# A change to a kernel

A Trainium2 kernel in raw Bass for eight cores. Each change is traced through the code before it is run; then its result is given, and at the end why.

## The inputs

From the reference program:

~~~python
kernel_name = 'mk_sandwich_d1_jaxref_1024_ff3187'
def setup_inputs(seed: int = 0):
    np.random.seed(seed)
    _w = jnp.asarray
    def _L0_attn_setup():
        import jax, jax.numpy as jnp
        import numpy as np
        B, S, H, HS, BLK = (4, 4096, 16, 1024, 64)
        D = HS // H
        key = jax.random.key(seed)
        ks = jax.random.split(key, 7)
        s = np.float32(1.0 / np.sqrt(HS))
        return {'hidden_states': jax.random.normal(ks[0], (B, S, HS), jnp.float32), 'Wq': jax.random.normal(ks[1], (HS, HS), jnp.float32) * s, 'bq': jax.random.normal(ks[2], (HS,), jnp.float32) * s, 'Wk': jax.random.normal(ks[3], (HS, HS), jnp.float32) * s, 'bk': jax.random.normal(ks[4], (HS,), jnp.float32) * s, 'Wv': jax.random.normal(ks[5], (HS, HS), jnp.float32) * s, 'bv': jax.random.normal(ks[6], (HS,), jnp.float32) * s}
    _L0_attn_in = _L0_attn_setup()
    def _L0_ffn_setup():
        import jax, jax.numpy as jnp
        import numpy as np
        DIM = 1024
        HIDDEN = 3072
        SCALE = 1.0 / 127.0
        def _dequant(w_int, dtype):
            return w_int.astype(dtype) * jnp.asarray(SCALE, dtype)
        key = jax.random.key(seed)
        k_x, k_g, k_u, k_d = jax.random.split(key, 4)
        x = jax.random.normal(k_x, (4, 2048, DIM), dtype=jnp.float32)
        w_gate = jax.random.randint(k_g, (HIDDEN, DIM), -127, 128, dtype=jnp.int32)
        w_up = jax.random.randint(k_u, (HIDDEN, DIM), -127, 128, dtype=jnp.int32)
        w_down = jax.random.randint(k_d, (DIM, HIDDEN), -127, 128, dtype=jnp.int32)
        return {'x': x, 'w_gate': w_gate, 'w_up': w_up, 'w_down': w_down}
    _L0_ffn_in = _L0_ffn_setup()
    _d = {
        "L0_attn_hidden_states": _L0_attn_in["hidden_states"],
        "L0_attn_Wq": _L0_attn_in["Wq"],
        "L0_attn_bq": _L0_attn_in["bq"],
        "L0_attn_Wk": _L0_attn_in["Wk"],
        "L0_attn_bk": _L0_attn_in["bk"],
        "L0_attn_Wv": _L0_attn_in["Wv"],
        "L0_attn_bv": _L0_attn_in["bv"],
        "L0_ffn_w_gate": _L0_ffn_in["w_gate"],
        "L0_ffn_w_up": _L0_ffn_in["w_up"],
        "L0_ffn_w_down": _L0_ffn_in["w_down"],
    }
    _x0 = _d["L0_attn_hidden_states"]
    _d["L0_attn_hidden_states"] = jax.random.normal(jax.random.fold_in(jax.random.key(seed), 1), (8, 4096, 1024), dtype=_x0.dtype)
    del _x0
    return _d
~~~

## The kernel

This version passes the check below. Lines that stand in the diff are not repeated here, as marked.

~~~python
import numpy as np
import concourse.bass as bass
import concourse.mybir as mybir
from concourse.bass_utils import run_bass_kernel_spmd
F32 = mybir.dt.float32
BF16 = mybir.dt.bfloat16
I32 = mybir.dt.int32
AF = mybir.ActivationFunctionType
ALU = mybir.AluOpType
S = 4096
DM = 1024
H = 16
FF = 3072
NT = S // 128
NCH = S // 512
NU = 8
NHC = FF // 128
QSCALE = 0.125
DQ = float(np.float32(1.0 / 127.0))
# ... lines 20 to 26 stand in the diff
        self.e, self.sem, self.n, self.seen = e, sem, 0, {}
    def sig(self, instr):
        instr.then_inc(self.sem, 1)
        self.n += 1
        return self.sem, self.n
    def need(self, *tokens):
        for t in tokens:
            if t is not None and self.seen.get(id(t[0]), 0) < t[1]:
                self.e.wait_ge(t[0], t[1])
                self.seen[id(t[0])] = t[1]
class Dma:
    def __init__(self, nc, name):
        self.sem, self.n = nc.alloc_semaphore(name), 0
    def sig(self, instr):
        instr.then_inc(self.sem, 16)
        self.n += 16
        return self.sem, self.n
def build_nc():
    nc = bass.Bass("TRN2", target_bir_lowering=False)
    def dram_in(name, shape, dtype):
        return nc.dram_tensor(name, shape, dtype, kind="ExternalInput").ap()
    x_in = dram_in("x_in", [S, DM], F32)
    wq_d = dram_in("wq", [NU, 128, 1024], F32)
    wk_d = dram_in("wk", [NU, 128, 1024], F32)
    wv_d = dram_in("wv", [2, 128, 4096], F32)
    bq_d = dram_in("bq", [128, NU], F32)
    bk_d = dram_in("bk", [128, NU], F32)
    bv_d = dram_in("bv", [1, DM], F32)
    wgT_d = dram_in("wgT", [NHC, 128, 1024], I32)
    wuT_d = dram_in("wuT", [NHC, 128, 1024], I32)
    wdT_d = dram_in("wdT", [NHC, 128, 1024], I32)
    out_d = nc.dram_tensor("out", [S, DM], F32, kind="ExternalOutput").ap()
    attn_d = nc.dram_tensor("attn_d", [S, DM], F32, kind="Internal").ap()
    x1_d = nc.dram_tensor("x1_d", [S, DM], F32, kind="Internal").ap()
    wgb_d = nc.dram_tensor("wgb_d", [NHC, 128, 1024], BF16, kind="Internal").ap()
    wub_d = nc.dram_tensor("wub_d", [NHC, 128, 1024], BF16, kind="Internal").ap()
    wdb_d = nc.dram_tensor("wdb_d", [NHC, 128, 1024], BF16, kind="Internal").ap()
    te, dv, ac, po, sy = nc.tensor, nc.vector, nc.scalar, nc.gpsimd, nc.sync
    TE = Eng(te, nc.alloc_semaphore("s_te"))
    DV = Eng(dv, nc.alloc_semaphore("s_dv"))
    AC = Eng(ac, nc.alloc_semaphore("s_ac"))
    PO = Eng(po, nc.alloc_semaphore("s_po"))
    SY = Eng(sy, None)
    base = (nc.sbuf_base + 31) // 32 * 32
# ... lines 71 to 93 stand in the diff
    hsw = at("hsw", PQ, NHC * 512, BF16)
    x2T = at("x2T", TOP, 2 * 4096, BF16)
# ... lines 96 to 114 stand in the diff
    tok = {}
    def stats(k, src, scale):
        st, mv = st_(k), mv_(k)
        dv.bn_stats(st[:, 0:6], src[:, 0:512])
        DV.need(DV.sig(dv.bn_stats(st[:, 6:12], src[:, 512:1024])))
        DV.need(DV.sig(dv.bn_aggr(mv, st)))
        t = DV.sig(dv.tensor_scalar(sc_(k, 0), mv[:, 1:2], scale, EPS, ALU.mult, ALU.add))
        PO.need(t, tok["mhalf"])
        return PO.sig(po.tensor_tensor(sc_(k, 1), sc_(k, 0), mhalf, ALU.pow))
    def normalise(k, out, src):
        return DV.sig(dv.tensor_scalar(out, src, mv_(k)[:, 0:1], sc_(k, 1),
# ... lines 126 to 133 stand in the diff
        SY.need(tok.get(("xn", t - 3)))
        tok["x", t] = d_x[t % 3].sig(sy.dma_start(
            xst[:, (t % 3) * DM:(t % 3 + 1) * DM], x_in[t * 128:(t + 1) * 128, :]))
# ... lines 137 to 171 stand in the diff
        rot_n[0] += 1
        TE.need(rot_free[b])
        return b, rot[:, b * 512:(b + 1) * 512]
# ... lines 175 to 191 stand in the diff
            ac.activation(kg[:, u * 128:(u + 1) * 128], bank[:, 0:128], AF.Identity,
                          bias=bk[:, u:u + 1], scale=1.0)
# ... lines 194 to 333 stand in the diff
                               p_unit(c, u, 0)[:, h, j * 128:(j + 1) * 128],
                               start=(j == 0), stop=(j == 3))
        t_g = TE.sig(mm)
        g = gacc[0:65, u * 256:(u + 1) * 256]
        DV.need(t_g, tok.get(("g", c - 1, u)))
        if c == 0:
# ... lines 340 to 350 stand in the diff
            mm = te.transpose(tb[:, i * 66:i * 66 + 65], blk, ident[0:65, 0:65])
        t_t = TE.sig(mm)
        par = as_n[0] % 2
        as_n[0] += 1
        rz = rzs[par]
        DV.need(t_t, tok.get(("as", par)), tok.get(("ns", par)))
# ... lines 357 to 378 stand in the diff
    d_at, d_xt2 = Dma(nc, "d_at"), [Dma(nc, "d_xt2%d" % i) for i in range(4)]
    d_xx = [Dma(nc, "d_xx%d" % i) for i in range(2)]
    d_xs = [Dma(nc, "d_xs%d" % i) for i in range(2)]
    def ln_load(i):
        t = tiles[i]
        SY.need(*tok["attn", t // 4])
        SY.need(tok.get(("x1", i - 1)), tok.get(("xfree", i - 2)), tok.get(("x1st", i - 2)))
        tok["at", i] = d_at.sig(sy.dma_start(attn[:], attn_d[t * 128:(t + 1) * 128, :]))
        tok["xx", i] = d_xx[i % 2].sig(sy.dma_start(
            xx[:, (i % 2) * DM:(i % 2 + 1) * DM], x_in[t * 128:(t + 1) * 128, :]))
    def ln_b(i):
        DV.need(tok["at", i])
        tok["r1", i] = stats(0, attn, 1.0)
    def ln_c(i):
        t = tiles[i]
        xs = xx[:, (i % 2) * DM:(i % 2 + 1) * DM]
        DV.need(tok["r1", i], tok["xx", i])
        DV.need(normalise(0, attn[:], attn[:]))
        tok["x1", i] = DV.sig(dv.tensor_add(xs, xs, attn[:]))
        PO.need(tok["x1", i])
        tok["x1st", i] = d_xs[i % 2].sig(po.dma_start(x1_d[t * 128:(t + 1) * 128, :], xs))
    def ln_d(i):
        DV.need(tok["x1", i])
        tok["r2", i] = stats(1, xx[:, (i % 2) * DM:(i % 2 + 1) * DM], 1.0)
    def ln_e(i):
        n, j = i // 4, i % 4
        DV.need(tok["r2", i], tok.get(("x2T", i - 1)))
        tok["xfree", i] = normalise(1, xn2[:], xx[:, (i % 2) * DM:(i % 2 + 1) * DM])
        SY.need(tok["xfree", i], tok.get(("gu", n - 2)))
        if n == 1:
            SY.need(tok["gdone"])
        tok["x2T", i] = d_xt2[j].sig(sy.dma_start_transpose(
            x2T[:, (n % 2) * 4096:(n % 2 + 1) * 4096].rearrange(
                "p (d k) -> p d k", d=8)[:, :, j * 128:(j + 1) * 128], xn2[:]))
# ... lines 413 to 489 stand in the diff
        ys = yp[:, (i % 2) * 1024:(i % 2 + 1) * 1024]
        SY.need(tok.get(("out", i - 1)), tok["x1st", i])
        t_x1 = d_xr.sig(sy.dma_start(x1r[:], x1_d[t * 128:(t + 1) * 128, :]))
        DV.need(tok["y", i])
        DV.need(stats(2, ys, S2 * S2))
        DV.need(DV.sig(dv.tensor_scalar(sc_(2, 2), sc_(2, 1), S2, None, ALU.mult)))
        AC.need(DV.sig(dv.scalar_tensor_tensor(sc_(2, 3), mv_(2)[:, 0:1], -1.0, sc_(2, 2),
                                               ALU.mult, ALU.mult)))
        t_n = AC.sig(ac.activation(ys, ys, AF.Identity, bias=sc_(2, 3), scale=sc_(2, 2)))
        DV.need(t_n, t_x1)
# ... lines 500 to 539 stand in the diff
                                   wd_sb[:, hc * DM + half * 512:hc * DM + (half + 1) * 512],
                                   start=(hc == 0), stop=(hc == NHC - 1))
            tok["y", i] = TE.sig(mm)
            y_tail(i)
    SY.need(tok["out", NT - 1])
    return nc
def kernel(L0_attn_hidden_states, L0_attn_Wq, L0_attn_bq, L0_attn_Wk, L0_attn_bk,
           L0_attn_Wv, L0_attn_bv, L0_ffn_w_gate, L0_ffn_w_up, L0_ffn_w_down):
    def rows(w, n):
        w = np.asarray(w).reshape(n, 128, -1, 128)
        return np.ascontiguousarray(w.transpose(0, 3, 2, 1)).reshape(n, 128, -1)
    x = np.roll(np.asarray(L0_attn_hidden_states), 64, axis=1)
    shared = {
        "wq": rows(L0_attn_Wq, 8), "wk": rows(L0_attn_Wk, 8),
        "wv": np.ascontiguousarray(np.asarray(L0_attn_Wv).reshape(2, 512, 8, 128).transpose(
            0, 3, 2, 1)).reshape(2, 128, 4096),
        "bq": np.ascontiguousarray(np.asarray(L0_attn_bq).reshape(8, 128).T),
        "bk": np.ascontiguousarray(np.asarray(L0_attn_bk).reshape(8, 128).T),
        "bv": np.ascontiguousarray(np.asarray(L0_attn_bv)).reshape(1, DM),
        "wgT": rows(L0_ffn_w_gate, 24), "wuT": rows(L0_ffn_w_up, 24),
        "wdT": np.ascontiguousarray(np.asarray(L0_ffn_w_down).T).reshape(24, 128, 1024),
    }
    nc = build_nc()
    in_maps = [{"x_in": np.ascontiguousarray(x[b]), **shared} for b in range(8)]
    res = run_bass_kernel_spmd(nc, in_maps, core_ids=list(range(8)))
    return np.stack([np.roll(res.results[b]["out"], -64, axis=0) for b in range(8)], axis=0)
~~~

## The check

Each version is built for the chip and then run in the instruction-level simulator with its race detector on. The run must end, and the outputs must be finite and agree with the reference within bounds. A version can fail by a data race, a semaphore race, a deadlock, NaN or inf, wrong values, a read of memory that it has not written, or a refusal by the build. The simulator fills memory that was never written with NaN and refuses most reads of bytes that still belong to an earlier tile.

## Change 1, to the kernel above

~~~diff
--- before.py
+++ after.py
@@ -20,7 +20,10 @@
 S2 = DQ * DQ
 EPS = 1e-5
 VW = H * 65
-BAND = [(2, 0, 0, 0, 3), (2, 192, 1, 1, 4), (3, 0, 2, 3, 4), (3, 256, 3, 5, 3)]
+BAND = [(2, 0, 0, 0, 3), (2, 192, 1, 1, 4), (2, 448, -1, 0, 1),
+        (3, 0, 2, 3, 4), (3, 256, 3, 5, 3), (3, 448, 4, 7, 1)]
+MASKS = [(2, 0, 128, 0), (2, 64, 192, 1), (2, 0, 384, 1), (2, 0, 448, -1),
+         (3, 64, 0, 2), (3, 0, 192, 2), (3, 64, 256, 3), (3, 64, 448, 4)]
 WQKV, MID, KV, PQ, TOP = 0, 49152, 98304, 147456, 172032
 class Eng:
     def __init__(self, e, sem):
@@ -71,23 +74,22 @@
     def at(name, off, cols, dtype):
         return nc.alloc_sbuf_tensor_at(name, [128, cols], dtype, offset=base + off)
     wk_sb = at("wk_sb", WQKV, 8192, BF16)
-    wq_sb = at("wq_sb", WQKV + 16384, 8192, BF16)
-    wv_sb = at("wv_sb", WQKV + 32768, 8192, BF16)
-    xT = at("xT", MID, 2 * 4096, BF16)
+    wv_sb = at("wv_sb", WQKV + 16384, 8192, BF16)
+    wq_sb = at("wq_sb", WQKV + 32768, 8192, BF16)
+    xTs = [at("xT%d" % i, MID + o, 4096, BF16) for i, o in enumerate((0, 32768, 8192))]
     xst = at("xst", MID + 16384, 3 * DM, F32)
     xn = at("xn", MID + 28672, 2 * DM, BF16)
-    bv_rep = at("bv_rep", MID + 32768, DM, F32)
-    qt0 = at("qt0", MID + 36864, 4096, BF16)
+    bv_rep = at("bv_rep", MID + 40960, DM, F32)
     qg = at("qg", MID + 45056, 1024, BF16)
     kg = at("kg", MID + 47104, 1024, BF16)
     kt = at("kt", KV, 3 * 4096, BF16)
     v_sb = at("v_sb", KV + 24576, 11 * VW, BF16)
+    gctx = at("gctx", KV + 16384, 2048, BF16)
     pb = at("pb", PQ, 2 * 4096, BF16)
-    qt1 = at("qt1", PQ + 16384, 4096, BF16)
+    qb = at("qb", PQ + 16384, 2 * 512, BF16)
     gacc = at("gacc", TOP + 8192, 2048, F32)
     ctxT = at("ctxT", TOP + 30720, 2048, BF16)
     ast = at("ast", TOP + 34816, 2 * 512, F32)
-    qts = (qt0, qt1)
     wg_sb = at("wg_sb", WQKV, NHC * 1024, BF16)
     wu_sb = at("wu_sb", MID, NHC * 1024, BF16)
     wd_sb = at("wd_sb", KV, NHC * 1024, BF16)
@@ -96,19 +98,19 @@
     xx = at("xx", TOP + 16384, 2 * DM, F32)
     attn = at("attn", TOP + 24576, DM, F32)
     xn2 = at("xn2", TOP + 28672, DM, BF16)
-    x1r = at("x1r", TOP + 30720, DM, F32)
-    sgb = at("sgb", TOP + 34816, 2 * 512, BF16)
+    sgb = at("sgb", TOP + 30720, 2 * 512, BF16)
+    x1r = at("x1r", TOP + 34816, DM, F32)
     ident = at("ident_sb", TOP + 38912, 128, BF16)
-    small = at("small", TOP + 39168, 128, F32)
+    small = at("small", TOP + 39168, 160, F32)
     bqs, bk = small[:, 0:8], small[:, 8:16]
     mhalf = small[:, 16:17]
-    rzs = small[:, 17:33], small[:, 106:122]
+    rzs = small[:, 17:33], small[:, 33:49]
     def st_(k):
-        return small[:, 34 + k * 12:46 + k * 12]
+        return small[:, 49 + k * 12:61 + k * 12]
     def mv_(k):
-        return small[:, 82 + k * 2:84 + k * 2]
+        return small[:, 109 + k * 2:111 + k * 2]
     def sc_(k, i):
-        return small[:, 90 + k * 4 + i:91 + k * 4 + i]
+        return small[:, 119 + k * 4 + i:120 + k * 4 + i]
     ps = nc.alloc_psum_tensor("ps", [128, 8 * 512], F32)
     rot, pc, psS = ps[:, 0:1024], ps[:, 1024:2048], ps[:, 2048:4096]
     gp, upp, yp = ps[:, 0:1024], ps[:, 1024:2048], ps[:, 2048:4096]
@@ -126,8 +128,10 @@
                                        ALU.subtract, ALU.mult))
     d_x = [Dma(nc, "d_x%d" % i) for i in range(3)]
     d_xt = [Dma(nc, "d_xt%d" % i) for i in range(4)]
-    d_w = [Dma(nc, "d_w%d" % i) for i in range(NU)]
-    d_wv, d_small, d_pc = Dma(nc, "d_wv"), Dma(nc, "d_small"), Dma(nc, "d_pc")
+    d_wk = [Dma(nc, "d_wk%d" % i) for i in range(4)]
+    d_wq = [Dma(nc, "d_wq%d" % i) for i in range(4)]
+    d_wv = [Dma(nc, "d_wv%d" % i) for i in range(2)]
+    d_small, d_pc = Dma(nc, "d_small"), Dma(nc, "d_pc")
     d_bv = Dma(nc, "d_bv")
     d_as = [Dma(nc, "d_as%d" % i) for i in range(2)]
     def x_load(t):
@@ -137,35 +141,48 @@
     tok["mhalf"] = DV.sig(dv.memset(mhalf, -0.5))
     for t in range(3):
         x_load(t)
-    for u in range(NU):
-        d_w[u].sig(po.dma_start(wk_sb[:, u * 1024:(u + 1) * 1024], wk_d[u]))
-        tok["w", u] = d_w[u].sig(po.dma_start(wq_sb[:, u * 1024:(u + 1) * 1024], wq_d[u]))
+    PO.need(PO.sig(po.memset(ident[:], 1.0)))
+    tok["id"] = PO.sig(po.affine_select(ident[:], ident[:], [[-1, 128]], ALU.is_equal, 0.0,
+                                        base=0, channel_multiplier=1))
     for n in range(2):
-        tok["wv"] = d_wv.sig(po.dma_start(wv_sb[:, n * 4096:(n + 1) * 4096], wv_d[n]))
+        tok["wv", n] = d_wv[n].sig(po.dma_start(wv_sb[:, n * 4096:(n + 1) * 4096], wv_d[n]))
+    for name, d_w, w_sb, w_d in (("wk", d_wk, wk_sb, wk_d), ("wq", d_wq, wq_sb, wq_d)):
+        for i in range(4):
+            tok[name, i] = d_w[i].sig(po.dma_start(
+                w_sb[:, i * 2048:(i + 1) * 2048].rearrange("p (u e) -> p u e", u=2),
+                w_d[2 * i:2 * i + 2].rearrange("u p e -> p u e")))
+    tok["ones"] = PO.sig(po.memset(v_sb[:, 64:11 * VW:65], 1.0))
     d_small.sig(ac.dma_start(bqs, bq_d))
     t_small = d_small.sig(ac.dma_start(bk, bk_d))
     tok["bv"] = d_bv.sig(ac.dma_start(bv_rep[:], bv_d.to_broadcast([128, DM])))
     DV.need(t_small)
     tok["bqs"] = DV.sig(dv.tensor_scalar(bqs, bqs, QSCALE, None, ALU.mult))
-    PO.need(PO.sig(po.memset(ident[:], 1.0)))
-    tok["id"] = PO.sig(po.affine_select(ident[:], ident[:], [[-1, 128]], ALU.is_equal, 0.0,
-                                        base=0, channel_multiplier=1))
-    tok["ones"] = PO.sig(po.memset(v_sb[:, 64:11 * VW:65], 1.0))
     def ln1_a(t):
         DV.need(tok["x", t])
-        tok["r0", t] = stats(3, xst[:, (t % 3) * DM:(t % 3 + 1) * DM], 1.0)
+        tok["r0", t] = stats(3 + t % 2, xst[:, (t % 3) * DM:(t % 3 + 1) * DM], 1.0)
     def ln1_b(t):
-        c, j = t // 4, t % 4
-        DV.need(tok["r0", t], tok.get(("xT", t - 2)))
-        tok["xn", t] = normalise(3, xn[:, (t % 2) * DM:(t % 2 + 1) * DM],
+        DV.need(tok["r0", t], tok.get(("xTr", t - 2)))
+        tok["xn", t] = normalise(3 + t % 2, xn[:, (t % 2) * DM:(t % 2 + 1) * DM],
                                  xst[:, (t % 3) * DM:(t % 3 + 1) * DM])
         if t + 3 < NT:
             x_load(t + 3)
-        SY.need(tok["xn", t], tok.get(("qkv", c - 2)))
-        tok["xT", t] = d_xt[j].sig(sy.dma_start_transpose(
-            xT[:, (c % 2) * 4096:(c % 2 + 1) * 4096].rearrange(
-                "p (d k) -> p d k", d=8)[:, :, j * 128:(j + 1) * 128],
-            xn[:, (t % 2) * DM:(t % 2 + 1) * DM]))
+    def xT_tile(t):
+        return xTs[t // 4 % 3].rearrange("p (d k) -> p d k", d=8)[
+            :, :, t % 4 * 128:(t % 4 + 1) * 128]
+    def xT_dma(t):
+        SY.need(tok["xn", t], tok.get(("qmm", t // 4 - 3)))
+        tok["xT", t] = tok["xTr", t] = d_xt[t % 4].sig(sy.dma_start_transpose(
+            xT_tile(t), xn[:, (t % 2) * DM:(t % 2 + 1) * DM]))
+    def xT_pe(t):
+        bank = psS[:, (t % 4) * 512:(t % 4 + 1) * 512].bitcast(BF16)
+        TE.need(tok["xn", t], tok["id"], tok.get(("xT", t - 4)))
+        for d in range(8):
+            mm = te.transpose(bank[:, d * 128:(d + 1) * 128],
+                              xn[:, (t % 2) * DM + d * 128:(t % 2) * DM + (d + 1) * 128], ident[:])
+        tok["xTr", t] = t_t = TE.sig(mm)
+        AC.need(t_t)
+        tok["xT", t] = AC.sig(ac.activation(
+            xT_tile(t), bank.rearrange("p (d k) -> p d k", d=8), AF.Identity))
     rot_free, rot_n = [None, None], [0]
     def rot_bank():
         b = rot_n[0] % 2
@@ -175,17 +192,19 @@
     def v_slot(t):
         return 10 if t == 0 else (t - 1) % 10
     def xT_sl(c, dc, lo, w):
-        o = (c % 2) * 4096 + dc * 512 + lo
-        return xT[:, o:o + w]
-    def qk_group(c, u, w_sb):
+        return xTs[c % 3][:, dc * 512 + lo:dc * 512 + lo + w]
+    def q_buf(c, u):
+        o = (c * NU + u) % 2 * 512
+        return qb[:, o:o + 512]
+    def qk_group(c, u, name, w_sb):
         b, bank = rot_bank()
-        TE.need(tok["w", u], *(tok["xT", 4 * c + j] for j in range(4)))
+        TE.need(tok[name, u // 2], *(tok["xT", 4 * c + j] for j in range(4)))
         for dc in range(8):
             mm = te.matmul(bank, w_sb[:, u * 1024 + dc * 128:u * 1024 + (dc + 1) * 128],
                            xT_sl(c, dc, 0, 512), start=(dc == 0), stop=(dc == 7))
         return b, bank, TE.sig(mm)
     def k_group(c, u):
-        b, bank, t = qk_group(c, u, wk_sb)
+        b, bank, t = qk_group(c, u, "wk", wk_sb)
         AC.need(t, t_small)
         o = (c % 3) * 4096 + u * 512
         if c == 0:
@@ -194,140 +213,98 @@
         rot_free[b] = tok["k", c, u] = AC.sig(ac.activation(
             kt[:, o:o + 512], bank, AF.Identity, bias=bk[:, u:u + 1], scale=1.0))
     def q_group(c, u):
-        b, bank, t = qk_group(c, u, wq_sb)
+        b, bank, t = qk_group(c, u, "wq", wq_sb)
+        tok["qmm", c] = t
         DV.need(t, tok["bqs"])
         if c == 0:
             dv.tensor_scalar(qg[:, u * 128:(u + 1) * 128], bank[:, 0:128],
                              QSCALE, bqs[:, u:u + 1], ALU.mult, ALU.add)
         rot_free[b] = tok["q", c, u] = DV.sig(dv.tensor_scalar(
-            qts[c % 2][:, u * 512:(u + 1) * 512], bank, QSCALE, bqs[:, u:u + 1],
+            q_buf(c, u), bank, QSCALE, bqs[:, u:u + 1],
             ALU.mult, ALU.add))
     def v_group(c, j, n):
         t = 4 * c + j
         b, bank = rot_bank()
-        TE.need(tok["wv"], *(tok["xT", 4 * c + i] for i in range(4)))
+        TE.need(tok["wv", n], tok["xT", t])
         for dc in range(8):
             mm = te.matmul(bank, xT_sl(c, dc, j * 128, 128),
                            wv_sb[:, n * 4096 + dc * 512:n * 4096 + (dc + 1) * 512],
                            start=(dc == 0), stop=(dc == 7))
         t_v = TE.sig(mm)
-        tok["qkv", c] = t_v
+        tok["vmm", c] = t_v
         DV.need(t_v, tok["bv"], tok["ones"])
         o = v_slot(t) * VW + n * 520
         rot_free[b] = tok["v", t, n] = DV.sig(dv.tensor_tensor(
             v_sb[:, o:o + 520].rearrange("p (h e) -> p h e", e=65)[:, :, 0:64],
             bank.rearrange("p (h e) -> p h e", e=64),
             bv_rep[:, n * 512:(n + 1) * 512].rearrange("p (h e) -> p h e", e=64), ALU.add))
-    def k_tile(k, u, h, lo=0, w=128):
+    def k_tile(k, u, h):
         if k == 0:
-            return kg[h * 64:h * 64 + 64, u * 128 + lo:u * 128 + lo + w]
-        o = (k // 4 % 3) * 4096 + u * 512 + (k % 4) * 128 + lo
-        return kt[h * 64:h * 64 + 64, o:o + w]
-    def v_tile(t, u, h, lo=0, w=128):
+            return kg[h * 64:h * 64 + 64, u * 128:u * 128 + 128]
+        o = (k // 4 % 3) * 4096 + u * 512 + (k % 4) * 128
+        return kt[h * 64:h * 64 + 64, o:o + 128]
+    def v_tile(t, u, h):
         o = v_slot(t) * VW + (2 * u + h) * 65
-        return v_sb[lo:lo + w, o:o + 65]
+        return v_sb[:, o:o + 65]
     def p_unit(c, u, i):
         o = ((c * NU + u) % 2 * 4 + i) * 1024
         return pb[:, o:o + 1024].rearrange("p (h e) -> p h e", h=2)
     s_free = [None, None]
     def scores(c, u, i, buf):
         TE.need(s_free[buf], tok["k", c, u], tok["q", c, u], tok["q", 0, u])
-        if c + 1 < NCH:
+        if i == 3 and c + 1 < NCH:
             TE.need(tok["k", c + 1, u])
         sp = psS[:, buf * 1024:(buf + 1) * 1024]
-        q = qts[c % 2]
-        lo, hi = 0, 512
-        pieces = []
+        q = q_buf(c, u)
         if i == 0:
-            for j in range(4):
-                pieces.append((j * 128, 4 * c + j, qg, u * 128, 128))
+            pieces = [(j * 128, 4 * c + j, qg[:, u * 128:(u + 1) * 128], 128) for j in range(4)]
         elif i == 1:
-            pieces.append((0, 0, q, u * 512, 512))
+            pieces = [(0, 0, q, 512)]
         else:
-            for unit, col, k, qb, n in BAND:
-                if unit == i and 4 * c + k > 0:
-                    pieces.append((col, 4 * c + k, q, u * 512 + qb * 64, n * 64))
-            lo = min(p[0] for p in pieces)
-            if i == 3:
-                hi = 448
-        mm = None
-        for col, k, qsrc, qo, w in pieces:
+            pieces = [(col, 4 * c + k, q[:, qf * 64:(qf + n) * 64], n * 64)
+                      for unit, col, k, qf, n in BAND if unit == i and 0 < 4 * c + k < NT]
+        for col, k, qs, w in pieces:
             for h in (0, 1):
                 mm = te.matmul(sp[:, h * 512 + col:h * 512 + col + w], k_tile(k, u, h),
-                               qsrc[h * 64:h * 64 + 64, qo:qo + w], start=True, stop=True)
-        if i == 2:
-            for h in (0, 1):
-                if c > 0:
-                    mm = te.matmul(sp[64:128, h * 512 + 448:h * 512 + 512],
-                                   k_tile(4 * c - 1, u, h, 64, 64),
-                                   q[h * 64:h * 64 + 64, u * 512:u * 512 + 64],
-                                   start=True, stop=True)
-                if c + 1 < NCH:
-                    mm = te.matmul(sp[0:64, h * 512 + 448:h * 512 + 512],
-                                   k_tile(4 * c + 4, u, h, 0, 64),
-                                   q[h * 64:h * 64 + 64, u * 512 + 448:u * 512 + 512],
-                                   start=True, stop=True)
+                               qs[h * 64:h * 64 + 64, :], start=True, stop=True)
         tok["s", c, u] = t_s = TE.sig(mm)
         AC.need(t_s)
         pu = p_unit(c, u, i)
-        sv = sp.rearrange("p (h e) -> p h e", h=2)
-        if i == 2 and c in (0, NCH - 1):
-            rows = slice(0, 64) if c == 0 else slice(64, 128)
-            ac.activation(pu[rows, :, 448:512], sv[rows, :, 448:512], AF.Exp)
-            hi = 448
-        s_free[buf] = tok["p", c, u, i] = AC.sig(
-            ac.activation(pu[:, :, lo:hi], sv[:, :, lo:hi], AF.Exp))
-        if i < 2:
-            return
-        masked = [(0, 384), (64, 192)] if i == 2 else [(0, 192), (64, 0), (64, 256)]
-        if i == 2 and c > 0:
-            masked.append((0, 128))
-        for row, col in masked:
-            PO.need(tok["p", c, u, i])
-            t_m = PO.sig(po.memset(pu[row:row + 64, :, col:col + 64], 0.0))
-            PO.need(t_m)
-        tok["m", c, u, i] = t_m
+        lo, hi = min(p[0] for p in pieces), max(p[0] + p[3] for p in pieces)
+        s_free[buf] = tok["p", c, u, i] = AC.sig(ac.activation(
+            pu[:, :, lo:hi], sp.rearrange("p (h e) -> p h e", h=2)[:, :, lo:hi], AF.Exp))
+        for unit, row, col, k in MASKS:
+            if unit == i and 0 < 4 * c + k < NT:
+                PO.need(tok["p", c, u, i], (PO.sem, PO.n))
+                tok["m", c, u] = PO.sig(po.memset(pu[row:row + 64, :, col:col + 64], 0.0))
+                PO.need(tok["m", c, u])
     def pv(c, u):
-        TE.need(tok.get("ctx"), tok["p", c, u, 1], tok["m", c, u, 2], tok["m", c, u, 3])
+        TE.need(tok.get("ctx"), tok["p", c, u, 1], tok["m", c, u])
         TE.need(*(tok["v", t, u // 4] for t in range(max(4 * c - 1, 0), min(4 * c + 5, NT))),
                 tok["v", 0, u // 4])
-        o = [pc[0:65, h * 512:(h + 1) * 512] for h in (0, 1)]
-        def behind(h):
-            if c > 0:
-                return te.matmul(o[h][:, 0:64], v_tile(4 * c - 1, u, h, 64, 64),
-                                 p_unit(c, u, 2)[64:128, h, 448:512], start=False, stop=False)
-        def ahead(h):
-            if c + 1 < NCH:
-                return te.matmul(o[h][:, 448:512], v_tile(4 * c + 4, u, h, 0, 64),
-                                 p_unit(c, u, 2)[0:64, h, 448:512], start=False, stop=False)
-        def band(h, n):
-            unit, col, k, qb, w = BAND[n]
-            if 4 * c + k > 0:
-                return te.matmul(o[h][:, qb * 64:(qb + w) * 64], v_tile(4 * c + k, u, h),
-                                 p_unit(c, u, unit)[:, h, col:col + w * 64],
-                                 start=False, stop=(n == 3))
         for h in (0, 1):
-            te.matmul(o[h], v_tile(0, u, h), p_unit(c, u, 1)[:, h, :], start=True, stop=False)
-        mm = behind(0)
-        mm = ahead(1) or mm
-        t_half = TE.sig(mm)
-        for h in (0, 1):
-            for n in (0, 1):
-                band(h, n)
-        TE.need(t_half)
-        behind(1)
-        ahead(0)
-        for h in (0, 1):
-            for n in (2, 3):
-                mm = band(h, n)
+            o = pc[0:65, h * 512:(h + 1) * 512]
+            te.matmul(o, v_tile(0, u, h), p_unit(c, u, 1)[:, h, :], start=True, stop=False)
+            for unit, col, k, qf, n in BAND:
+                if 0 < 4 * c + k < NT:
+                    mm = te.matmul(o[:, qf * 64:(qf + n) * 64], v_tile(4 * c + k, u, h),
+                                   p_unit(c, u, unit)[:, h, col:col + n * 64], start=False,
+                                   stop=(4 * c + k == min(4 * c + 4, NT - 1)))
         t_pv = TE.sig(mm)
         par = (c * NU + u) % 2
         DV.need(t_pv)
         tok["ctx"] = tok["ctxT", c, u] = DV.sig(dv.tensor_copy(
             ctxT[0:65, par * 1024:(par + 1) * 1024], pc[0:65, :]))
-    def pv_g(c, u):
+    def side_bank(spare):
+        if spare is None:
+            b, bank = rot_bank()
+            return bank, lambda t: rot_free.__setitem__(b, t)
+        TE.need(*s_free, tok.get(("spare", spare)))
+        return (psS[:, spare * 512:(spare + 1) * 512],
+                lambda t: tok.__setitem__(("spare", spare), t))
+    def pv_g(c, u, spare=None):
         TE.need(tok["p", c, u, 0])
-        b, bank = rot_bank()
+        bank, free = side_bank(spare)
         for h in (0, 1):
             for j in range(4):
                 mm = te.matmul(bank[0:65, h * 128:(h + 1) * 128], v_tile(4 * c + j, u, h),
@@ -340,11 +317,12 @@
             ins = dv.tensor_copy(g, bank[0:65, 0:256])
         else:
             ins = dv.tensor_tensor(g, bank[0:65, 0:256], g, ALU.add)
-        rot_free[b] = tok["g", c, u] = DV.sig(ins)
+        tok["g", c, u] = DV.sig(ins)
+        free(tok["g", c, u])
     as_n = [0]
-    def to_tokens(blocks, dst):
+    def to_tokens(blocks, dst, spare=None):
         TE.need(tok["id"])
-        b, bank = rot_bank()
+        bank, free = side_bank(spare)
         tb = bank.bitcast(BF16)
         n = len(blocks)
         for i, blk in enumerate(blocks):
@@ -357,22 +335,23 @@
         t_r = DV.sig(dv.reciprocal(rz[:, 0:n], tb[:, 64:n * 66:66]))
         DV.need(t_r)
         a = ast[:, par * 512:par * 512 + n * 64]
-        rot_free[b] = tok["ns", par] = t_n = DV.sig(dv.tensor_tensor(
+        tok["ns", par] = t_n = DV.sig(dv.tensor_tensor(
             a.rearrange("p (b e) -> p b e", e=64),
             tb[:, 0:n * 66].rearrange("p (b e) -> p b e", e=66)[:, :, 0:64],
             rz[:, 0:n].rearrange("p (b o) -> p b o", o=1).to_broadcast([128, n, 64]), ALU.mult))
+        free(t_n)
         SY.need(t_n)
         tok["as", par] = d_as[par].sig(sy.dma_start(
             dst, a.rearrange("p (t e) -> p t e", t=dst.shape[1])))
         tok["T"] = t_t
-    def ctx_out(c, u):
+    def ctx_out(c, u, spare=None):
         par = (c * NU + u) % 2
         TE.need(tok["ctxT", c, u])
         j0 = 1 if c == 0 else 0
         blocks = [ctxT[0:65, par * 1024 + h * 512 + j * 128:par * 1024 + h * 512 + (j + 1) * 128]
                   for j in range(j0, 4) for h in (0, 1)]
         to_tokens(blocks, attn_d.rearrange("(t p) e -> p t e", p=128)[
-            :, 4 * c + j0:4 * c + 4, u * 128:(u + 1) * 128])
+            :, 4 * c + j0:4 * c + 4, u * 128:(u + 1) * 128], spare)
         tok["attn", c] = (tok["as", 0], tok.get(("as", 1)))
     order = [1, 2, 3, 4, 5, 6, 7, 0]
     tiles = [4 * c + j for c in order for j in range(4)]
@@ -413,77 +392,66 @@
     ln_steps = (ln_load, ln_b, ln_c, ln_d, ln_e)
     casts = [(w[i], wb[i]) for w, wb in ((wgT_d, wgb_d), (wuT_d, wub_d), (wdT_d, wdb_d))
              for i in range(NHC)]
-    for t in range(4):
-        ln1_a(t)
+    d_wf = [Dma(nc, "d_wf%d" % i) for i in range(NHC // 2)]
+    d_wd = [Dma(nc, "d_wd%d" % i) for i in range(NHC // 2)]
+    def ffn_load(i, w_sb, w_d, d):
+        return d[i].sig(po.dma_start(
+            w_sb[:, i * 2048:(i + 1) * 2048].rearrange("p (u e) -> p u e", u=2),
+            w_d[2 * i:2 * i + 2].rearrange("u p e -> p u e")))
+    def gate_up_load(i):
+        ffn_load(i, wg_sb, wgb_d, d_wf)
+        tok["wf", i] = ffn_load(i, wu_sb, wub_d, d_wf)
+    ln1_a(0)
+    ln1_a(1)
+    ln1_b(0)
+    xT_pe(0)
+    v_n = 0
+    for t in range(1, 8):
+        if t + 1 < 8:
+            ln1_a(t + 1)
         ln1_b(t)
+        xT_pe(t)
+        v_group(0, v_n % 4, v_n // 4)
+        v_n += 1
+    v_group(0, 3, 1)
     for u in range(NU):
         k_group(0, u)
-        q_group(0, u)
-        (ln1_a if u % 2 == 0 else ln1_b)(4 + u // 2)
-    for j in range(4):
-        for n in range(2):
-            v_group(0, j, n)
-    lag = []
-    for c in range(NCH):
+    q_group(0, 0)
+    slots = [(c, u) for c in range(NCH) for u in range(NU)]
+    v_order = [(0, 0), (1, 0), (2, 0), (0, 1), (1, 1), (2, 1), (3, 0), (3, 1)]
+    for n, (c, u) in enumerate(slots):
         more = c + 1 < NCH
+        if n == 56:
+            PO.need(tok["cast"], tok["k", 7, 7], tok["vmm", 7], tok["qmm", 6], tok["xT", NT - 1])
+        scores(c, u, 0, 0)
+        scores(c, u, 1, 1)
         if more:
-            v_group(c + 1, 0, 0)
-            v_group(c + 1, 0, 1)
-            k_group(c + 1, 0)
-        for u in range(NU):
-            scores(c, u, 0, 0)
-            scores(c, u, 1, 1)
-            if more and u + 1 < NU:
-                k_group(c + 1, u + 1)
-            if more:
-                q_group(c + 1, u)
-            scores(c, u, 2, 0)
-            scores(c, u, 3, 1)
-            if more and u < 6:
-                v_group(c + 1, 1 + u // 2, u % 2)
-            lag.append((c, u))
-            if len(lag) >= 2:
-                pv(*lag[-2])
-                pv_g(*lag[-2])
-            if len(lag) >= 3:
-                ctx_out(*lag[-3])
-            if c + 2 < NCH:
-                (ln1_a if u % 2 == 0 else ln1_b)(4 * (c + 2) + u // 2)
-            if c >= 6:
-                i, k = 2 * (c - 6) + u // 4, u % 4
-                if k == 0:
-                    ln_load(i)
-                ln_steps[1 + k](i)
-            n = c * NU + u
-            for w, wb in casts[n * 9 // 7:(n + 1) * 9 // 7]:
-                tok["cast"] = d_pc.sig(po.dma_start(wb, w))
-        if c == 6:
-            d_wf = [Dma(nc, "d_wf%d" % i) for i in range(NHC)]
-            SY.need(tok["cast"], tok["qkv", 7], tok["q", 7, 7], tok["k", 7, 7],
-                    tok["v", 31, 1], tok["s", 6, 7])
-            for hc in range(22):
-                d_wf[hc].sig(sy.dma_start(wg_sb[:, hc * 1024:(hc + 1) * 1024], wgb_d[hc]))
-                d_wf[hc].sig(sy.dma_start(wu_sb[:, hc * 1024:(hc + 1) * 1024], wub_d[hc]))
-    SY.need(tok["s", 7, 7])
-    for hc in range(22, 24):
-        d_wf[hc].sig(sy.dma_start(wg_sb[:, hc * 1024:(hc + 1) * 1024], wgb_d[hc]))
-        d_wf[hc].sig(sy.dma_start(wu_sb[:, hc * 1024:(hc + 1) * 1024], wub_d[hc]))
-    pv(7, 7)
-    pv_g(7, 7)
-    ctx_out(7, 6)
-    ctx_out(7, 7)
-    DV.need(tok["g", 7, 7])
-    TE_T = tok["T"]
-    DV.need(TE_T)
-    tok["gdone"] = t_gd = DV.sig(dv.tensor_copy(ctxT[0:65, :], gacc[0:65, :]))
-    TE.need(t_gd)
-    for n in range(2):
-        to_tokens([ctxT[0:65, (8 * n + h) * 128:(8 * n + h + 1) * 128] for h in range(8)],
-                  attn_d[0:128, n * 512:(n + 1) * 512].rearrange("p (o e) -> p o e", o=1))
-    tok["attn", 0] = (tok["as", 0], tok["as", 1])
-    SY.need(TE_T, tok["T"])
-    for hc in range(NHC):
-        d_wf[hc].sig(sy.dma_start(wd_sb[:, hc * DM:(hc + 1) * DM], wdb_d[hc]))
+            k_group(c + 1, u)
+        if n + 1 < len(slots):
+            q_group(*slots[n + 1])
+        if n >= 2:
+            ctx_out(*slots[n - 2])
+        if n >= 1:
+            pv(*slots[n - 1])
+        scores(c, u, 2, 0)
+        scores(c, u, 3, 1)
+        if more:
+            v_group(c + 1, *v_order[u])
+        if n >= 1:
+            pv_g(*slots[n - 1])
+        if c + 2 < NCH:
+            t = 4 * (c + 2)
+            for f, j in (((ln1_a, 0),), ((ln1_b, 0), (xT_dma, 0), (ln1_a, 1)),
+                         ((ln1_b, 1), (xT_dma, 1)), ((ln1_a, 2),),
+                         ((ln1_b, 2), (xT_dma, 2), (ln1_a, 3)),
+                         ((ln1_b, 3), (xT_dma, 3)), (), ())[u]:
+                f(t + j)
+        if 3 <= c < 7 and u != 1 and u < 6:
+            ln_steps[max(u - 1, 0)](c - 3)
+        for w, wb in casts[n * 9 // 7:(n + 1) * 9 // 7]:
+            tok["cast"] = d_pc.sig(po.dma_start(wb, w))
+        if not more:
+            gate_up_load(u)
     d_xr, d_out = Dma(nc, "d_xr"), Dma(nc, "d_out")
     def y_tail(i):
         t = tiles[i]
@@ -500,40 +468,72 @@
         tok["yf", i] = DV.sig(dv.tensor_add(x1r[:], x1r[:], ys))
         PO.need(tok["yf", i])
         tok["out", i] = d_out.sig(po.dma_start(out_d[t * 128:(t + 1) * 128, :], x1r[:]))
-    TE.need(*rot_free, *s_free, tok["ctx"])
-    AC.need(*tok["attn", 0])
+    def gate(g):
+        n, hc = g // NHC, g % NHC
+        xTn = x2T[:, (n % 2) * 4096:(n % 2 + 1) * 4096]
+        p2 = slice((g % 2) * 512, (g % 2 + 1) * 512)
+        if g < 2:
+            TE.need(rot_free[g])
+        TE.need(*(tok["x2T", 4 * n + j] for j in range(4)))
+        TE.need(tok.get(("sg", g - 2)), tok["wf", hc // 2])
+        for dc in range(8):
+            mm = te.matmul(gp[:, p2], wg_sb[:, hc * 1024 + dc * 128:hc * 1024 + (dc + 1) * 128],
+                           xTn[:, dc * 512:(dc + 1) * 512], start=(dc == 0), stop=(dc == 7))
+        tok["gate", g] = TE.sig(mm)
+    def up(g):
+        n, hc = g // NHC, g % NHC
+        xTn = x2T[:, (n % 2) * 4096:(n % 2 + 1) * 4096]
+        p2 = slice((g % 2) * 512, (g % 2 + 1) * 512)
+        TE.need(tok.get(("hu", g - 2)), tok["ctx"])
+        for dc in range(8):
+            mm = te.matmul(upp[:, p2], wu_sb[:, hc * 1024 + dc * 128:hc * 1024 + (dc + 1) * 128],
+                           xTn[:, dc * 512:(dc + 1) * 512], start=(dc == 0), stop=(dc == 7))
+        tok["gu", n] = t_u = TE.sig(mm)
+        AC.need(tok["gate", g], tok.get(("hu", g - 2)))
+        tok["sg", g] = AC.sig(ac.activation(sgb[:, p2], gp[:, p2], AF.Silu, scale=DQ))
+        DV.need(tok["sg", g], t_u)
+        tok["hu", g] = DV.sig(dv.tensor_tensor(hsw[:, hc * 512:(hc + 1) * 512],
+                                               upp[:, p2], sgb[:, p2], ALU.mult))
+    gate(0)
+    ctx_out(7, 6, 0)
+    AC.need(tok["T"])
+    pv(7, 7)
+    gate(1)
+    pv_g(7, 7, 1)
+    DV.need(tok["g", 7, 7])
+    tok["gdone"] = t_gd = DV.sig(dv.tensor_copy(gctx[0:65, :], gacc[0:65, :]))
+    PO.need(tok["s", 7, 7])
+    for i in range(8, 12):
+        gate_up_load(i)
+    up(0)
+    ctx_out(7, 7, 2)
+    up(1)
+    TE.need(t_gd)
+    for n in range(2):
+        to_tokens([gctx[0:65, (8 * n + h) * 128:(8 * n + h + 1) * 128] for h in range(8)],
+                  attn_d[0:128, n * 512:(n + 1) * 512].rearrange("p (o e) -> p o e", o=1),
+                  3 if n == 0 else 1)
+    tok["attn", 0] = (tok["as", 0], tok["as", 1])
+    PO.need(tok["T"])
+    for i in range(NHC // 2):
+        tok["wd", i] = ffn_load(i, wd_sb, wdb_d, d_wd)
+    SY.need(*tok["attn", 0])
     for n in range(NCH):
-        xTn = x2T[:, (n % 2) * 4096:(n % 2 + 1) * 4096]
-        TE.need(*(tok["x2T", 4 * n + j] for j in range(4)))
         for hc in range(NHC):
             g = NHC * n + hc
-            p2 = slice((g % 2) * 512, (g % 2 + 1) * 512)
-            TE.need(tok.get(("sg", g - 2)), (d_wf[hc].sem, 32))
-            for dc in range(8):
-                mm = te.matmul(gp[:, p2], wg_sb[:, hc * 1024 + dc * 128:hc * 1024 + (dc + 1) * 128],
-                               xTn[:, dc * 512:(dc + 1) * 512], start=(dc == 0), stop=(dc == 7))
-            t_g = TE.sig(mm)
-            TE.need(tok.get(("hu", g - 2)))
-            for dc in range(8):
-                mm = te.matmul(upp[:, p2], wu_sb[:, hc * 1024 + dc * 128:hc * 1024 + (dc + 1) * 128],
-                               xTn[:, dc * 512:(dc + 1) * 512], start=(dc == 0), stop=(dc == 7))
-            t_u = TE.sig(mm)
-            AC.need(t_g, tok.get(("hu", g - 2)))
-            tok["sg", g] = AC.sig(ac.activation(sgb[:, p2], gp[:, p2], AF.Silu, scale=DQ))
-            DV.need(tok["sg", g], t_u)
-            tok["hu", g] = DV.sig(dv.tensor_tensor(hsw[:, hc * 512:(hc + 1) * 512],
-                                                   upp[:, p2], sgb[:, p2], ALU.mult))
+            if g >= 2:
+                gate(g)
+                up(g)
             i, step = 4 * (n + 1) + hc // 6, hc % 6
             if n + 1 < NCH and step < 5:
                 ln_steps[step](i)
-        tok["gu", n] = t_u
         for tt in range(4):
             i = 4 * n + tt
             ys = yp[:, (i % 2) * 1024:(i % 2 + 1) * 1024]
-            TE.need(tok.get(("yf", i - 2)))
+            TE.need(tok.get(("yf", i - 2)), *(tok["spare", k] for k in range(4)))
             for hc in range(NHC):
                 if tt == 0:
-                    TE.need(tok["hu", NHC * n + hc], (d_wf[hc].sem, 48))
+                    TE.need(tok["hu", NHC * n + hc], tok["wd", hc // 2])
                 for half in (0, 1):
                     mm = te.matmul(ys[:, half * 512:(half + 1) * 512],
                                    hsw[:, hc * 512 + tt * 128:hc * 512 + (tt + 1) * 128],
~~~

### Trace

1. Hunks in order.
- BAND gains k=-1 and k=4 pieces; MASKS is new.
- SBUF moves: wv/wq swap, three xTs, bv_rep, gctx over kt's third slot, qb, sgb and x1r swap, small grows to 160.
- `stats` slots become five. Weight semaphores are split (d_wk, d_wq, d_wv) with two-tile DMAs.
- Prologue transposes go through PE and psS (xT_pe); later ones use xT_dma.
- q_buf, scores and pv use full tiles. side_bank takes psS banks for the tail.
- Main loop is one slot list. FFN loads move to Pool. gate/up are split, and the tail is interleaved with gate 0 and 1.

2. Band algebra. Relative key tile k holds blocks 2k and 2k+1. k=-1 serves query 0 and only block -1 is valid, so rows 0-63 at col 448 are zeroed: `(2, 0, 448, -1)`. k=0 serves queries 0-2 and masks row 0 at 128. k=1 starts at col 192 with query 1: row 64 at 192, row 0 at 384. k=2: row 64 at 0, row 0 at 192. k=3: row 64 at 256. k=4 serves query 7 and masks row 64 at 448. All are correct. At c=0 unit 2 has only cols 192:448, and lo/hi give that. At c=7 unit 3 ends at 448. No Exp column is unwritten, since each key tile gives all 128 partitions.

3. Does pv accumulate rightly? The first matmul starts 512 columns of the bank for h; the rest add to subranges. Stop falls on k=4, or k=3 at c=7 (min(32,31)=31). Each h has its own bank. pv waits on `tok["m", c, u]`, the last unit-3 memset, which waited on unit 3's Exp and so covers unit 2.

4. Small tile: st 49..108, mv 109..118, sc 119..138, rzs 17..48. Disjoint and inside 160. End: 172032+39168+640 = 211840 plus base, against about 212992 (208 KiB). Slack is 1152 bytes less base; growth is 128 bytes. The value of base is not printed, but the old layout with 1280 fitted.

5. MID bytes: xT0 0-8191, xT2 8192-16383, xst 16384-28671, xn 28672-32767, xT1 32768-40959, bv_rep 40960-45055, qg 45056-47103, kg to 49151. Disjoint.

6. Prologue. xT_pe(t) writes psS bank 4+t%4 as 1024 bf16, waits for `("xT", t-4)`, and ACT copies it out. ln1_b(t) waits xTr t-2 before rewriting xn. ln1_a(t+1) reads x t+1, loaded in ln1_b(t-2), and uses the other stats slot. v_group(0,j,0) at t=j+1 needs xT j, present. Do scores(0,0) overwrite psS before ACT has read tile 7? Scores wait `tok["k",0,0]`, a later count on strict-FIFO ACT. Closed. Transposes have unit step and even runs, which the Trainium skill's PSUM page allows for 2-byte output.

7. Can xT_dma clobber a live chunk? For t=12 (slot (1,1)) it waits qmm 0, the token of q_group(0,7) from slot 6. K and V groups of chunk 0 precede it on PE. For chunk 7 (t=28..31, issued in c=5) it waits qmm 4, last set in slot 38. Chunk 2 goes into fresh xT2.

8. q_buf: slot n issues q_group(n+1) between the score pairs; it writes parity n+1, last read by scores(n-1). DV waits a later PE token. MATMULs complete in program order, as the TensorE page states. kt slot (c+1)%3 replaces chunk c-2, last read by scores(c-1,u,2); ACT waits the later matmul. scores unit 3 waits k c+1.

9. V ring: at c, v_group (c+1,0,0) replaces tile 4c-6, last used in chunk c-2. pv_g(c-1,7), issued after it, reads 4c-4..4c-1. Tile 4c+5 replaces 4c-5 at u=1, after pv(c-1,7). pv(c,4) at slot 5 needs v(4c+4,1), made at u=3. All keys exist when looked up.

10. pb and ctxT: pv and pv_g(n-2) precede scores(n) on PE. ctx_out(n-2) precedes pv(n-1), whose copy writes the half of n-3. Closed.

11. FFN loads. At n=56 casts are complete in issue (56*9//7=72) and Pool waits the full count. Loads 0-7 cover wk, wv, and MID 0-32767. Waits: k77, vmm7, qmm6, xT31. Chunk 7 lives in xT1 and wq sits at 32768, both untouched. Is tile 30's transpose covered, on another semaphore? k_group(7) on PE waited for all four tiles, and k77 follows. Loads 8-11 wait `tok["s", 7, 7]`, after q_group(7,7) and the last kg/qg reads; DV's last bv_rep read is covered through pv(7,6)'s wait for v(31,1).

12. Tail. Gate 0 and 1 wait rot_free and no later code takes rot banks. ctx_out(7,6,0), pv_g(..,1), ctx_out(7,7,2), then spares 3 and 1 all wait s_free and their spare. sgb occupies TOP+30720..32767, the ctxT parity-0 half. Slot 62 is parity 0; `AC.need(tok["T"])` follows its transpose. pv(7,7) writes parity 1. up(0) waits `tok["ctx"]` after pv(7,7), so pc is free. hsw hc 0 and 1 cover pb bytes 0-2047, slot 62's unit 0, already consumed; pv_g(7,7) reads parity 1 before gate 2.

13. gctx lies in kt slot 2 (chunk 5), last read in scores(6,u); chunk 7 uses slots 1 and 0. wd loads wait the final T, after every gctx, kt and v_sb read. x1r lies on ast; SY waits both `tok["attn", 0]` tokens first. yp waits all four spares, each set.

14. LN early: c=3..6 run i=0..3 with attn chunk 1, whose ctx_out ended at slot 17. They write x2T's first 8192 bytes; gacc starts at TOP+8192. i=4 onward waits gdone. gu n-2 is final when read.

15. Hang? Every wait names a token already made in emission order, and the wf and wd totals (32 and 16) match. `xTs[...]` is rearranged on the handle, as the library permits. The riskiest new access is sgb over ctxT, closed by `AC.need(tok["T"])`; next are the early wg/wu loads, closed by the n==56 waits. No fault was found; the forecast is a pass, with slight residue for SBUF slack and builder behaviour.

Verdict before the run: it passes the check (chance of passing: 87 in 100).

### Result

The version passed the check. It also gave the right result on a Trainium2 chip.

## Why change 1 passed

A near version failed with a data race:

~~~text
RaceCondition: Serialization hazard (Pool instruction with Q7 core 4 writing SBUF partitions 64-79 then Pool instruction with Q7 core 0 writing SBUF partitions 64-79): the earlier instruction is Pool instruction #32 and engine Pool is only synchronized with Pool instructions through #31 when the current instruction issues; two Q7 cores both reading, or both writing, the same 16 SBUF partitions at the same time can corrupt data and hang the Pool engine (seen on trn2 hardware). Make the Pool engine wait for the earlier instruction's completion before it issues the current one.
Earlier instruction:
[cut]
~~~

From that version to this one:

~~~diff
--- before.py
+++ after.py
@@ -276,5 +276,5 @@
         for unit, row, col, k in MASKS:
             if unit == i and 0 < 4 * c + k < NT:
-                PO.need(tok["p", c, u, i])
+                PO.need(tok["p", c, u, i], (PO.sem, PO.n))
                 tok["m", c, u] = PO.sig(po.memset(pu[row:row + 64, :, col:col + 64], 0.0))
                 PO.need(tok["m", c, u])
@@ -497,4 +497,5 @@
     gate(0)
     ctx_out(7, 6, 0)
+    AC.need(tok["T"])
     pv(7, 7)
     gate(1)
~~~

The easiest place to break is the Pool queue, where two instructions that start at different partitions follow each other. `stats` issues `po.tensor_tensor(sc_(k, 1), sc_(k, 0), mhalf, ALU.pow)` over all 128 partitions from 0, so Q7 core 4 writes partitions 64-79. A memset on `pu[row:row + 64, ...]` with row 64 starts there, so core 0 writes 64-79. The rule comes from the message: two cores writing the same 16 partitions need a wait on completion. The Trainium skill's GPSIMD page adds that consecutive Pool instructions are no barrier between cores.

The near version waited only `PO.need(tok["p", c, u, i])`, an ACT token. That orders Exp, not the pow. The message shows Pool instruction #32 unwaited and names cores 4 and 0. The pair is likely a pow from `ln1_a`, issued after the previous slot's masks, and the next slot's first mask, `(2, 64, 192, 1)` at c=0; the message is cut before it names them.

`(PO.sem, PO.n)` makes Pool wait for its own latest counted instruction, the pow included. The opposite order is held by `PO.need(tok["m", c, u])` after each memset. Slot 0 is likely safe without the new wait: tile 7's pow reaches the scores through `tok["r0", t]`, the transpose and the K group.

The trace in hindsight. The right forecast rests on incomplete grounds: step 3 follows the mask memsets only to `tok["m", c, u]`, and no step asks which Q7 cores the pow and a row-64 memset use, the place where the near version failed. Step 12 rightly closes `sgb` over `ctxT`: gate 0's token precedes the transposes of slot 62, so `AC.need(tok["T"])` is needed; the near version lacked that line too, but its message concerns only the Pool queue, and no run without that line alone is shown. Recounts hold: 1152 bytes of slack less base in step 4, slot 38 in step 7, 72 casts in step 11. The result settles the doubts over SBUF space and the builder. The separate chip run gave the right result.

To carry over. When Pool memsets on half the partitions are mixed with full-width Pool instructions, check that Pool waits for its own latest instruction before each one whose start partition differs; a wait on ACT does not imply it.
